# A change to a kernel

A Trainium2 kernel in raw Bass. Each change is traced through the code before it is run; then its result is given, and at the end why.

## The kernel

This version passes the check below. Parts that the changes do not touch are left out, as marked.

~~~python
from contextlib import ExitStack
import concourse.bass as bass
from concourse import mybir
F32 = mybir.dt.float32
BF16 = mybir.dt.bfloat16
I32 = mybir.dt.int32
ALU = mybir.AluOpType
ACT = mybir.ActivationFunctionType
X = mybir.AxisListType.X
P = 128
BIG = 1.0e30
NODE_BITS = 13
# ... lines 13 to 19 left out
        self.heads, self.rank, _ = q.shape
        self.hidden = w1.shape[1]
        self.experts0 = wd.shape[0]
        self.experts1, _, self.hidden1 = w1x.shape
        self.edges = edge_index.shape[1]
        self.nodes = self.rows * self.steps
        self.cols = self.nodes // P
        self.tiles = self.steps // P
        self.per_part = self.edges // P
        self.group_t = 64
# ... lines 30 to 33 left out
class Core:
    def __init__(self, nc, ctx):
        self.nc, self.ctx = nc, ctx
        self.sems = {}
    def sb(self, name, shape, dt=F32, ctx=None):
        return (ctx or self.ctx).enter_context(self.nc.sbuf_tensor(name, shape, dt))
    def ps(self, name, shape, ctx):
        return ctx.enter_context(self.nc.psum_tensor(name, shape, F32))
    def sem(self, name):
        assert name not in self.sems
        self.sems[name] = self.ctx.enter_context(self.nc.semaphore(name))
        return self.sems[name]
    def dram(self, name, shape, dt=F32):
        return self.nc.dram_tensor(name, shape, dt, kind="Internal").ap()
    def clear(self, sems, gathers=()):
        with self.nc.Block() as block:
            @block.sync
            def _(sp):
                for s in sems:
                    sp.sem_clear(s)
            @block.gpsimd
            def _(pool):
                for s in gathers:
                    pool.dma_reset(range(s.num, s.num + 1))
                    pool.sem_clear(s)
# ... lines 59 to 61 left out
def load_weights(core, s, m, w):
    nc = core.nc
    H, R, D = s.heads, s.rank, s.dim
# ... lines 65 to 68 left out
    sb = core.sb
# ... lines 70 to 86 left out
    m.w1x = sb("w1x", [D, n1, s.hidden1])
    m.b1x = sb("b1x", [P, n1])
    m.w2x = sb("w2x", [P, n1, D])
    m.b2x = sb("b2x", [P, n1, D])
    m.first_slot = sb("first_slot", [P, 8])
    m.minus_half = sb("minus_half", [P, s.cols])
    m.iota_t = sb("iota_t", [P, 8], I32)
    m.part_sign = sb("part_sign", [P, 1])
    m.query = sb("query", [P, s.rows, s.query_cols], I32)
    m.tok = sb("tok", [P, s.cols], I32)
# ... lines 97 to 102 left out
    with ExitStack() as ctx:
# ... lines 104 to 107 left out
        tok_in = sb("tok_in", [s.cols, P], I32, ctx)
        tok_f = sb("tok_f", [s.cols, P], F32, ctx)
        pidx = sb("pidx", [P, 1], I32, ctx)
        turn_ps = core.ps("turn_ps", [P, 8, 512], ctx)
        with nc.Block() as block:
            @block.sync
            def _(sp):
# ... lines 115 to 121 left out
                for i, a in enumerate((w["L1_ffn_att_src"], w["L1_ffn_att_dst"])):
                    sp.dma_start(att[:, i, :, :].rearrange("p a b -> p (a b)"),
                                 a.rearrange("(o h) e -> o (h e)", o=1).to_broadcast([D, 16])).then_inc(raw_in, 16)
# ... lines 125 to 129 left out
                sp.dma_start(m.w1x[:], w["L1_ffn_W1"].rearrange("e d f -> d e f")).then_inc(weights_in, 16)
                sp.dma_start(m.w2x[:], w["L1_ffn_W2"].rearrange("e f d -> f e d")).then_inc(weights_in, 16)
                rows = ((m.bg[:], w["L0_ffn_bg"]), (m.bgat[:], w["L1_ffn_b_gat"]), (m.gamma[:], w["L1_ffn_ln_gamma"]),
                        (m.beta[:], w["L1_ffn_ln_beta"]))
                for to, a in rows:
                    sp.dma_start(to, a.rearrange("(o n) -> o n", o=1).to_broadcast([P, a.shape[0]])).then_inc(weights_in, 16)
                for to, a in ((m.bd, w["L0_ffn_bd"]), (m.b2x, w["L1_ffn_b2"])):
                    sp.dma_start(to[:].rearrange("p e d -> p (e d)"),
                                 a.rearrange("(o e) d -> o (e d)", o=1).to_broadcast([P, a.shape[0] * D])).then_inc(weights_in, 16)
                with nc.allow_non_contiguous_dma(reason="bias columns, a few hundred elements"):
                    sp.dma_start(m.b1[:], w["L0_ffn_b1"].rearrange("(c p) -> p c", p=P)).then_inc(weights_in, 16)
                    sp.dma_start(m.b1x[:], w["L1_ffn_b1"].rearrange("e p -> p e")).then_inc(weights_in, 16)
                sp.wait_ge(weights_in, 16 * (6 + hc + 4 + 2 + 2 - 1))
            @block.gpsimd
            def _(pool):
                pool.memset(m.ident[:], 0.0)
                pool.memset(m.minus_half[:], -0.5)
                pool.iota(m.iota_t[:], [[-1, 8]], base=8, channel_multiplier=0)
                pool.iota(pidx[:], [[0, 1]], base=0, channel_multiplier=1)
                pool.iota(m.query[:], [[P * s.query_cols, s.rows], [P, s.query_cols]], base=0, channel_multiplier=1)
                pool.drain()
                pool.affine_select(out=m.ident[:], in_=m.ident[:], compare_op=ALU.not_equal, fill=1.0, base=0,
                                   pattern=[[-1, P]], channel_multiplier=1).then_inc(ident_made, 1)
            @block.tensor
            def _(pe):
                pe.wait_ge(ident_made, 1)
                pe.wait_ge(toks_float, 1)
                pe.wait_ge(raw_in, 16 * (2 * groups + 7))
                n = 0
                for i in range(2):
                    for g in range(groups):
                        pe.transpose(turn_ps[0:D, n, 0:P], qraw[:, i, g, :], m.ident[:]).then_inc(turned, 1)
                        n += 1
                for i in range(3):
                    pe.transpose(turn_ps[0:D, n, 0:D], raw1[:, i, :], m.ident[0:D, 0:D]).then_inc(turned, 1)
                    n += 1
                pe.transpose(turn_ps[:, n, 0:s.cols], tok_f[:], m.ident[0:s.cols, 0:s.cols]).then_inc(turned, 1)
            @block.vector
            def _(v):
                v.wait_ge(raw_in, 16 * (2 * groups + 7))
                v.tensor_copy(tok_f[:], tok_in[:]).then_inc(toks_float, 1)
                v.tensor_tensor(prod[:], att[:], m.wnode[:, 0:16].rearrange("p (h e) -> p h e", h=4)[:, None, :, :].to_broadcast([D, 2, 4, 4]), ALU.mult)
# ... lines 172 to 188 left out
                v.tensor_copy(m.tok[:], turn_ps[:, n, 0:s.cols])
def embed_and_sort(core, s, m, w):
    nc = core.nc
    D = s.dim
    parts = 125
    per = s.vocab // parts
    smooth = core.dram("smooth", [s.vocab, D])
    m.keys = core.dram("keys", [s.edges // 32, 32], I32)
    m.keys_before = core.dram("keys_before", [s.edges + P], I32)
    m.pivot_row = core.dram("pivot_row", [1, P], I32)
    m.pivots = core.dram("pivots", [P, 64], I32)
    m.h = core.sb("h", [P, s.cols, D])
    m.pivot1 = core.sb("pivot1", [P, P], I32)
    F = s.per_part
    table_in = core.sem("table_in")
    pair_summed = core.sem("pair_summed")
# ... lines 205 to 217 left out
    with ExitStack() as ctx:
        halo = core.sb("halo", [parts, per + 4, D], F32, ctx)
        pair = core.sb("pair", [parts, per, D], F32, ctx)
        acc = core.sb("acc", [parts, per, D], F32, ctx)
        ends = core.sb("ends", [P, 2, F], I32, ctx)
        buf = [core.sb(f"sort{i}", [P, F], F32, ctx) for i in range(2)]
        ibuf = [b[:].bitcast(I32) for b in buf]
        first = core.sb("first", [P, 64], F32, ctx)
        sentinel = core.sb("sentinel", [1, 1], I32, ctx)
        turn_ps = core.ps("sort_ps", [P, 4, 512], ctx)
        with nc.Block() as block:
            @block.sync
            def _(sp):
# ... lines 231 to 233 left out
                sp.dma_start(halo[1:parts, 0:2, :], rows[0:parts - 1, per - 2:per, :]).then_inc(table_in, 16)
                sp.dma_start(halo[0:parts - 1, per + 2:per + 4, :], rows[1:parts, 0:2, :]).then_inc(table_in, 16)
                for r in range(2):
                    sp.dma_start(halo[0:1, r, :], w["L0_tok_emb"][0:1, :]).then_inc(table_in, 16)
                    sp.dma_start(halo[parts - 1:parts, per + 2 + r, :], w["L0_tok_emb"][s.vocab - 1:s.vocab, :]).then_inc(table_in, 16)
                sp.wait_ge(smoothed, 1)
                sp.dma_start(smooth.rearrange("(p r) d -> p r d", p=parts), acc[:]).then_inc(smooth_out, 16)
                sp.wait_ge(sorted_, 1)
                sp.dma_start(m.keys.rearrange("(p b) f -> p (b f)", p=P), ibuf[0]).then_inc(keys_out, 16)
                sp.dma_start(m.keys_before[1:s.edges + 1].rearrange("(p f) -> p f", p=P), ibuf[0]).then_inc(keys_out, 16)
                sp.dma_start(m.keys_before[0:1].rearrange("(o n) -> o n", o=1), sentinel[:]).then_inc(keys_out, 16)
                sp.dma_start(m.pivots, first[:].bitcast(I32)).then_inc(keys_out, 16)
                with nc.allow_non_contiguous_dma(reason="one key a partition"):
                    sp.dma_start(m.pivot_row.rearrange("o p -> p o"), first[:, 0:1].bitcast(I32)).then_inc(pivot_in, 16)
                sp.wait_ge(pivot_in, 16)
                sp.dma_start(m.pivot1[:], m.pivot_row.to_broadcast([P, P])).then_inc(pivot_in, 16)
                sp.wait_ge(pivot_in, 32)
                sp.wait_ge(keys_out, 64)
            @block.gpsimd
            def _(pool):
                pool.wait_ge(table_in, 16 * 7)
                pool.tensor_tensor(pair[:], halo[:, 1:per + 1, :], halo[:, 3:per + 3, :], ALU.add).then_inc(pair_summed, 1)
                pool.wait_ge(smooth_out, 16)
                for c in range(s.cols):
                    gather(pool, m.h[:, c, :], smooth, m.tok[:, c:c + 1]).then_inc(tokens_in, 16)
                pool.wait_ge(tokens_in, 16 * s.cols)
            @block.tensor
            def _(pe):
                cur = 1
                for t in range(TURNS):
                    pe.wait_ge(ready_to_turn, t + 1)
                    if t:
                        pe.wait_ge(half_copied, 2 * t)
                    src = m.turn_src[t]
                    for k in range(16):
                        last = pe.transpose(turn_ps[:, k // 4, (k % 4) * P:(k % 4 + 1) * P],
                                            buf[src][:, k * P:(k + 1) * P], m.ident[:])
                    last.then_inc(turn_made, 1)
            @block.scalar
            def _(act):
                for t in range(TURNS):
                    act.wait_ge(turn_made, t + 1)
                    act.copy(buf[1 - m.turn_src[t]][:, F // 2:F], turn_ps[:, 2:4, :].rearrange("p a b -> p (a b)")).then_inc(half_copied, 1)
            @block.vector
            def _(v):
                v.memset(sentinel[:], 0)
                v.wait_ge(edges_in, 16)
                src, dst = ends[:, 0, :], ends[:, 1, :]
                v.tensor_scalar(ibuf[0], src, s.nodes - 1, None, ALU.is_ge)
                v.tensor_scalar(ibuf[1], dst, s.nodes, NODE_BITS + 1, ALU.bitwise_and, ALU.logical_shift_left)
                v.drain()
# ... lines 285 to 311 left out
                def turn():
                    t = state["turn"]
                    v.nop().then_inc(ready_to_turn, 1)
# ... lines 315 to 319 left out
                free_bits = F.bit_length() - 1
# ... lines 321 to 349 left out
                v.nop().then_inc(sorted_, 1)
def turn_sources(s):
    free_bits, part_bits, cur, out = s.per_part.bit_length() - 1, 7, 0, []
# ... lines 353 to 361 left out
class Attention:
    def __init__(self, core, s, tag, heads, rank, mem, ps):
        self.s, self.heads, self.rank, self.mem, self.ps = s, heads, rank, mem, ps
        sem = core.sem
# ... lines 366 to 376 left out
    def tensor(self, pe, qb, kb, qT, kT, values):
        s, T = self.s, self.s.tiles
        K = self.rank + 1
        half = s.steps // 2
        n_max = [0]
        def max_tile(h, c):
            for u in range(2):
# ... lines 384 to 386 left out
                pe.matmul(self.ps.lo[:, n % 2, :], qb(h)[:, c * P:(c + 1) * P], kb(h)[:, u * half:(u + 1) * half],
                          start=True, stop=True).then_inc(self.max_scored, 1)
                n_max[0] += 1
        def shift_row(h):
            pe.wait_ge(self.shift_ready, h + 1)
            for c in range(T):
                last = pe.matmul(self.ps.lo[0:1, c // 4, (c % 4) * P:(c % 4 + 1) * P], self.mem.shift[:, h % 2, c:c + 1],
                                 self.mem.ident[:], start=True, stop=True)
            last.then_inc(self.shift_turned, 1)
        def score(h, c):
# ... lines 397 to 401 left out
            for u in range(2):
                last = pe.matmul(self.ps.mid[:, n % 2, u * half:(u + 1) * half], kT(h)[0:K, c * P:(c + 1) * P],
                                 qT(h)[0:K, u * half:(u + 1) * half], start=True, stop=True)
            last.then_inc(self.scored, 1)
        def weigh(h, c):
# ... lines 407 to 410 left out
            for i in range(T):
                last = pe.matmul(self.ps.hi[:, i // 4, (i % 4) * 65:(i % 4 + 1) * 65],
                                 self.mem.probs[:, n % 3, i * P:(i + 1) * P], values(h, c),
                                 start=(c == 0 and i % 4 == 0), stop=(c == T - 1), skip_group_check=True)
            last.then_inc(self.weighted, 1)
# ... lines 416 to 435 left out
    def vector(self, v, qT, residual, scale):
# ... lines 437 to 448 left out
        def add(h):
# ... lines 450 to 462 left out
            v.nop().then_inc(self.head_added, 1)
# ... lines 464 to 470 left out
def tower(core, s, m, w):
    nc = core.nc
    T, D, H, R = s.tiles, s.dim, s.heads, s.rank
    half = s.steps // 2
# ... lines 475 to 477 left out
    NE = s.experts0
    QC = s.query_cols
    m.x4T = core.sb("x4T", [D, s.nodes])
    m.node = core.sb("node", [P, s.cols, 24])
    m.starts = core.sb("starts", [P, s.rows, QC])
    sem = core.sem
# ... lines 484 to 489 left out
    with ExitStack() as ctx:
        sb = lambda name, shape, dt=F32: core.sb("tw_" + name, shape, dt, ctx)
# ... lines 492 to 504 left out
        HT = qT[:, 2:2 + hc, :]
# ... lines 506 to 522 left out
        ps = Store()
        ps.lo = core.ps("lo", [P, 2, 512], ctx)
        ps.mid = core.ps("mid", [P, 2, 1024], ctx)
        ps.hi = core.ps("hi", [P, 2, 512], ctx)
        a0 = Attention(core, s, "a0", H, R, mem, ps)
        a1 = Attention(core, s, "a1", 1, D, mem, ps)
        with nc.Block() as block:
            @block.vector
            def _(v):
                v.memset(kT[R:R + 1, :, :], 1.0)
                v.memset(k1T[D:D + 1, :], 1.0)
                v.memset(V[:, :, :, 64:65], 1.0)
        with nc.Fori(0, s.rows) as b:
            cols = bass.ts(b, T)
            with nc.Block() as block:
                @block.gpsimd
                def _(pool):
                    def inverse_root(n):
                        pool.wait_ge(q["lnd"], n)
                        pool.drain()
                        pool.tensor_scalar(stat[:, 2, :], stat[:, 1, :], 1.0 / D, 1e-5, ALU.mult, ALU.add)
                        pool.drain()
                        pool.tensor_tensor(stat[:, 3, :], stat[:, 2, :], m.minus_half[:, 0:T], ALU.pow).then_inc(q["powed"], 1)
                    inverse_root(1)
                    pool.wait_ge(q["piv_ready"], 1)
                    for j in range(QC):
                        gather(pool, piv2[:, j, :], m.pivots, row_i[:, j:j + 1]).then_inc(piv_in, 16)
                    pool.wait_ge(q["blk_ready"], 1)
                    for j in range(QC):
                        gather(pool, blk[:, j, :], m.keys, blk_i[:, j:j + 1]).then_inc(blk_in, 16)
                    pool.wait_ge(piv_in, 16 * QC)
                    pool.wait_ge(blk_in, 16 * QC)
                    for n in range(2, 5):
                        inverse_root(n)
                @block.tensor
                def _(pe):
                    def turn(n, slot, free):
# ... lines 560 to 562 left out
                        for c in range(T):
                            last = pe.transpose(ps.mid[0:D, slot, c * P:(c + 1) * P], xln[:, c, :], m.ident[:])
                        last.then_inc(q["turned"], 1)
                    def wide(out, left, right):
                        for u in range(2):
                            last = pe.matmul(out[:, u * half:(u + 1) * half], left, right[:, u * half:(u + 1) * half],
# ... lines 569 to 594 left out
                    for c in range(T):
                        for k in range(hc):
                            last = pe.matmul(ps.lo[:, 0, c * NE:(c + 1) * NE], HT[:, k, c * P:(c + 1) * P], m.wg[:, k, :],
                                             start=(k == 0), stop=(k == hc - 1))
                    last.then_inc(q["gate_scored"], 1)
                    for c in range(T):
                        if c >= 2:
                            pe.wait_ge(q["routed_taken"], c - 1)
                        for k in range(hc):
                            last = pe.matmul(ps.hi[:, c % 2, :], HT[:, k, c * P:(c + 1) * P],
                                             m.wd[:, k, :, :].rearrange("p e d -> p (e d)"), start=(k == 0), stop=(k == hc - 1))
                        last.then_inc(q["routed_scored"], 1)
# ... lines 607 to 610 left out
                    for c in range(T):
                        last = pe.matmul(ps.hi[:, 0, c * D:(c + 1) * D], xT[:, c * P:(c + 1) * P], m.wv1T[:], start=True, stop=True)
                    last.then_inc(q["v_scored"], 1)
# ... lines 614 to 619 left out
                    for c in range(T):
                        last = pe.matmul(ps.hi[:, 0, c * 24:(c + 1) * 24], xT[:, c * P:(c + 1) * P], m.wnode[:], start=True, stop=True)
                    last.then_inc(q["nodes_scored"], 1)
                @block.scalar
                def _(act):
                    def take_turn(n):
                        act.wait_ge(q["turned"], n)
                        act.copy(xT[:], ps.mid[0:D, 0, :]).then_inc(q["turn_taken"], 1)
                    take_turn(1)
                    for n in range(2 * groups):
# ... lines 630 to 633 left out
                        act.copy(staged[:, n % 2, :], ps.mid[:, n % 2, :]).then_inc(q["staged"], 1)
                        act.drain()
                        for j in range(per // 2):
                            last = act.copy(to[0:R, per * (n // 2) + j, :], staged[R * j:R * j + R, n % 2, :])
                        last.then_inc(q["a_took"], 1)
# ... lines 639 to 641 left out
                    for c in range(hc):
                        act.wait_ge(q["hidden_scored"], c + 1)
                        act.activation(HT[:, c, :], ps.mid[:, c % 2, :], ACT.Gelu, bias=m.b1[:, c:c + 1]).then_inc(q["hidden_taken"], 1)
# ... lines 645 to 647 left out
                    for n, to in enumerate((q1T, k1T)):
                        act.wait_ge(q["projected"], 2 * groups + n + 1)
                        act.copy(to[0:D, :], ps.mid[0:D, 1 - n, :]).then_inc(q["staged"], 1)
# ... lines 651 to 655 left out
                def _(v):
                    res = m.h[:, cols, :]
                    def norm(n):
# ... lines 659 to 662 left out
                        v.tensor_tensor(xln[:], res, stat[:, 0, :, None].to_broadcast([P, T, D]), ALU.subtract)
# ... lines 664 to 668 left out
                        v.nop().then_inc(q["lnd"], 1)
                        v.wait_ge(q["powed"], n)
                        v.tensor_tensor(xln[:], xln[:], stat[:, 3, :, None].to_broadcast([P, T, D]), ALU.mult).then_inc(q["normed"], 1)
                    query = m.query[:, bass.ts(b, 1), :].rearrange("p a b -> p (a b)")
                    v.tensor_tensor(cmp[:], m.pivot1[:].bitcast(F32)[:, None, :].to_broadcast([P, QC, P]),
                                    query.bitcast(F32)[:, :, None].to_broadcast([P, QC, P]), ALU.is_lt)
# ... lines 675 to 681 left out
                    for n in range(2 * groups):
# ... lines 683 to 685 left out
                        for j in range(per // 2, per):
                            last = v.tensor_copy(to[0:R, per * (n // 2) + j, :], staged[R * j:R * j + R, n % 2, :])
                        last.then_inc(q["v_took"], 1)
# ... lines 689 to 692 left out
                    v.tensor_tensor(cmp[:, :, 0:64], piv2[:].bitcast(F32), query.bitcast(F32)[:, :, None].to_broadcast([P, QC, 64]), ALU.is_lt)
# ... lines 694 to 703 left out
                    v.tensor_tensor(cmp[:, :, 0:32], blk[:].bitcast(F32), query.bitcast(F32)[:, :, None].to_broadcast([P, QC, 32]), ALU.is_lt)
# ... lines 705 to 707 left out
                    v.scalar_tensor_tensor(m.starts[:, bass.ts(b, 1), :].rearrange("p a b -> p (a b)"), where[:, 1, :], 32.0,
# ... lines 709 to 711 left out
                    v.tensor_tensor(logit[:], ps.lo[:, 0, 0:T * NE].rearrange("p (c e) -> p c e", e=NE),
                                    m.bg[:, None, :].to_broadcast([P, T, NE]), ALU.add)
# ... lines 714 to 716 left out
                    v.tensor_tensor(logit[:], logit[:], small[:, 0, :, None].to_broadcast([P, T, NE]), ALU.subtract)
                    v.drain()
                    v.nop().then_inc(q["logits_ready"], 1)
# ... lines 720 to 724 left out
                    v.tensor_tensor(logit[:], logit[:], small[:, 1, :, None].to_broadcast([P, T, NE]), ALU.mult)
# ... lines 726 to 728 left out
                    v.tensor_tensor(gate[:], logit[:], small[:, 2, :, None].to_broadcast([P, T, NE]), ALU.is_equal)
                    v.drain()
                    v.tensor_tensor(gate[:], gate[:], m.first_slot[:, None, 0:NE].to_broadcast([P, T, NE]), ALU.mult)
# ... lines 732 to 734 left out
                    v.tensor_tensor(gate[:], gate[:], small[:, 3, :, None].to_broadcast([P, T, NE]), ALU.is_equal)
# ... lines 736 to 738 left out
                    for c in range(T):
# ... lines 740 to 742 left out
                        v.tensor_tensor(mixed[:, c % 2, :, :], mixed[:, c % 2, :, :], gate[:, c, :, None].to_broadcast([P, NE, D]), ALU.mult)
# ... lines 744 to 749 left out
                    for n, (to, of) in enumerate(((qb, q1T), (kb, k1T))):
                        v.wait_ge(q["staged"], 2 * groups + n + 1)
                        v.tensor_copy(to[0:D, 0, :], of[0:D, :]).then_inc(q["v_took"], 1)
# ... lines 753 to 757 left out
                    v.tensor_copy(m.node[:, cols, :], ps.hi[:, 0, 0:T * 24].rearrange("p (c f) -> p c f", f=24))
            core.clear(list(q.values()) + a0.sems + a1.sems, (piv_in, blk_in))
def node_tables(core, s, m):
    nc = core.nc
    C = s.cols
    m.table = core.dram("table", [s.nodes, 24])
    m.dst_table = core.dram("dst_table", [s.nodes, 4])
    start_line = core.dram("start_line", [s.rows * s.query_cols * P])
    m.dst_line = core.dram("dst_line", [s.edges, 4])
# ... lines 767 to 772 stand in the diff
    zeroed = sem("line_zeroed")
    starts_turned = sem("starts_turned")
    starts_placed = sem("starts_placed")
    starts_written = sem("starts_written")
    starts_read = sem("starts_read")
    runs_turned = sem("runs_turned")
    place_ready = sem("place_ready")
    scattered = sem("scattered")
    NQ = s.rows * s.query_cols
    with ExitStack() as ctx:
        sb = lambda name, shape, dt=F32: core.sb("nt_" + name, shape, dt, ctx)
        rows = sb("rows", [P, C, 24])
        zeros = sb("zeros", [P, 1024])
        startsT = sb("startsT", [P, 2, P])
        line = sb("line", [2 * C, 2, P])
        place = sb("place", [P, C])
        place_i = sb("place_i", [P, C], I32)
        empty = sb("empty", [P, C])
        ps = core.ps("nt_ps", [P, 4, 512], ctx)
        with nc.Block() as block:
            @block.vector
            def _(v):
                v.memset(zeros[:], 0.0).then_inc(rows_built, 1)
                heads = rows[:, :, 0:20].rearrange("p c (h f) -> p c h f", f=5)
                for h in range(4):
                    v.tensor_copy(rows[:, :, 5 * h:5 * h + 4], m.node[:, :, 4 * h:4 * h + 4])
                    v.memset(rows[:, :, 5 * h + 4:5 * h + 5], 1.0)
                v.tensor_copy(rows[:, :, 20:24], m.node[:, :, 16:20])
                v.drain()
                v.nop().then_inc(rows_built, 1)
# ... lines 803 to 806 left out
                v.tensor_copy(m.begin[:].rearrange("p i c -> p (i c)"), ps[:, 1, 0:2 * C])
                v.tensor_copy(m.after[:].rearrange("p i c -> p (i c)"), ps[:, 1, 2 * C:4 * C])
                v.drain()
                v.tensor_tensor(empty[:], m.begin[:, 0, :], m.after[:, 0, :], ALU.is_equal)
                v.drain()
# ... lines 812 to 817 stand in the diff
                pe.transpose(ps[:, 0, 0:P], flat[:, 0:P], m.ident[:])
                pe.transpose(ps[0:NQ - P, 0, P:2 * P], flat[:, P:NQ], m.ident[:]).then_inc(starts_turned, 1)
                pe.wait_ge(starts_read, 32)
                pe.transpose(ps[:, 1, 0:2 * C], line[:, 0, :], m.ident[:])
                pe.transpose(ps[:, 1, 2 * C:4 * C], line[:, 1, :], m.ident[:]).then_inc(runs_turned, 1)
            @block.sync
            def _(sp):
                sp.wait_ge(rows_built, 1)
                for i in range(8):
                    sp.dma_start(m.dst_line.rearrange("(i p r) f -> i p (r f)", i=8, p=P)[i], zeros[:]).then_inc(zeroed, 16)
                sp.wait_ge(rows_built, 2)
                sp.dma_start(m.table.rearrange("(c p) f -> p c f", p=P), rows[:]).then_inc(written, 16)
                sp.dma_start(m.dst_table.rearrange("(c p) f -> p c f", p=P), m.node[:, :, 20:24]).then_inc(written, 16)
                sp.wait_ge(starts_placed, 1)
                sp.dma_start(start_line[0:P * P].rearrange("(c p) -> c p", p=P), startsT[:, 0, :]).then_inc(starts_written, 16)
                sp.dma_start(start_line[P * P:NQ * P].rearrange("(c p) -> c p", p=P), startsT[0:NQ - P, 1, :]).then_inc(starts_written, 16)
                sp.wait_ge(starts_written, 32)
                sp.dma_start(line[:, 0, :], start_line[0:2 * s.nodes].rearrange("(c p) -> c p", p=P)).then_inc(starts_read, 16)
                sp.dma_start(line[:, 1, :], start_line[1:2 * s.nodes + 1].rearrange("(c p) -> c p", p=P)).then_inc(starts_read, 16)
                sp.wait_ge(written, 32)
                sp.dma_start(m.last_row[:], m.table[s.nodes - 1:s.nodes, :].to_broadcast([P, 24])).then_inc(written, 16)
                sp.wait_ge(written, 48)
            @block.gpsimd
            def _(pool):
                pool.wait_ge(place_ready, 1)
                pool.wait_ge(zeroed, 16 * 8)
                for c in range(C):
                    pool.indirect_dma_start(out=m.dst_line, out_offset=bass.IndirectOffsetOnAxis(ap=place_i[:, c:c + 1], axis=0),
                                            in_=m.node[:, c, 20:24], in_offset=None, bounds_check=s.edges - 1,
                                            oob_is_err=False).then_inc(scattered, 16)
                pool.wait_ge(scattered, 16 * C)
def edges(core, s, m, w):
    nc = core.nc
    TT, G = s.group_t, s.groups
    NX = s.experts1
    D = s.dim
    m.results = core.dram("results", [s.edges, 24])
    m.row_sum = core.sb("row_sum", [P, G, 20])
    m.row_max = core.sb("row_max", [P, G, 4])
    m.row_open = core.sb("row_open", [P, G])
    m.expert = core.sb("expert", [P, s.cols, NX, D])
    sem = core.sem
# ... lines 860 to 863 left out
    gathered = sem("ed_gathered")
    row_dst_in = sem("ed_row_dst_in")
# ... lines 866 to 868 left out
    hid_scored = sem("ed_hid_scored")
# ... lines 870 to 876 stand in the diff
        before = sb("before", [P, TT], I32)
        src = sb("src", [P, TT], I32)
        run = sb("run", [P, 2, TT], I32)
        row_dst = sb("row_dst", [P, 1], I32)
# ... lines 881 to 896 left out
        acc = sb("acc", [P, 20, TT])
# ... lines 898 to 907 stand in the diff
                    sp.dma_start(key[:], m.keys.rearrange("(g p a) f -> g p (a f)", g=G, p=P)[bass.ts(g, 1)].rearrange("o p t -> (o p) t")).then_inc(keys_in, 16)
                    sp.dma_start(before[:], m.keys_before[0:s.edges].rearrange("(g p t) -> g p t", g=G, p=P)[bass.ts(g, 1)].rearrange("o p t -> (o p) t")).then_inc(keys_in, 16)
                    sp.dma_start(fill[:], m.dst_line.rearrange("(g p t) f -> g p t f", g=G, p=P)[bass.ts(g, 1)].rearrange("o p t f -> (o p) t f")).then_inc(fills_in, 16)
                    sp.wait_ge(row_built, 1)
                    sp.dma_start(m.results.rearrange("(g p t) f -> g p t f", g=G, p=P)[bass.ts(g, 1)].rearrange("o p t f -> (o p) t f"), rowout[:]).then_inc(stored, 16)
                    sp.wait_ge(stored, 16)
                @block.gpsimd
                def _(pool):
                    pool.wait_ge(src_ready, 1)
                    gather(pool, row_fill[:], m.dst_table, row_dst[:]).then_inc(row_dst_in, 16)
                    for t in range(TT):
# ... lines 919 to 943 stand in the diff
                                   arg[:, 1, :, None, :].to_broadcast([P, 4, 5, TT]), ACT.Exp).then_inc(exped, 1)
                @block.vector
                def _(v):
                    v.wait_ge(keys_in, 32)
                    v.tensor_scalar(src[:], key[:], s.nodes - 1, None, ALU.bitwise_and)
                    v.tensor_scalar(run[:, 0, :], key[:], NODE_BITS, None, ALU.logical_shift_right)
                    v.tensor_scalar(run[:, 1, :], before[:], NODE_BITS, None, ALU.logical_shift_right)
# ... lines 951 to 953 left out
                    v.nop().then_inc(src_ready, 1)
# ... lines 955 to 959 left out
                    v.tensor_scalar(m.row_open[:, bass.ts(g, 1)], one[:, 0:1], -BIG, None, ALU.mult)
# ... lines 961 to 964 left out
                    v.tensor_copy(carry4[:], carry[:, None, :].to_broadcast([P, 4, TT]))
# ... lines 966 to 968 left out
                    v.tensor_scalar(reset[:], carry4[:], BIG, -BIG, ALU.mult, ALU.add)
                    v.wait_ge(row_dst_in, 16)
                    v.scalar_tensor_tensor(fillT[:, :, 0], row_fill[:], one[:, 1:2], fillT[:, :, 0], ALU.mult, ALU.add)
# ... lines 972 to 981 stand in the diff
                    v.scalar_tensor_tensor(flat(e), flat(z), 0.2, flat(z), ALU.mult, ALU.max)
# ... lines 983 to 991 left out
                    v.nop().then_inc(logits_ready, 1)
                    v.wait_ge(exped, 1)
                    v.tensor_tensor(msg[:].rearrange("p (h f) t -> p h f t", f=5),
                                    got[:, :, 0:20].rearrange("p t (h f) -> p h f t", f=5),
                                    weight[:, :, None, :].to_broadcast([P, 4, 5, TT]), ALU.mult)
# ... lines 997 to 1001 left out
                    v.tensor_copy(m.row_sum[:, bass.ts(g, 1), :], acc[:, :, TT - 1:TT].rearrange("p f o -> p o f"))
                    v.tensor_copy(m.row_max[:, bass.ts(g, 1), :], mx[:, :, TT - 1:TT].rearrange("p f o -> p o f"))
# ... lines 1004 to 1010 stand in the diff
    rows = G * P
    carried = core.dram("carried", [rows + 1, 24])
    sem = core.sem
# ... lines 1014 to 1030 left out
    with ExitStack() as ctx:
        sb = lambda name, shape, dt=F32: core.sb("fi_" + name, shape, dt, ctx)
        value = [sb(f"value{i}", [P, C, 24]) for i in range(2)]
        place = sb("place", [P, 3, C])
        place_i = sb("place_i", [P, 3, C], I32)
        with ExitStack() as ctx2:
            sb2 = lambda name, shape, dt=F32: core.sb("fi_" + name, shape, dt, ctx2)
            pack = sb2("pack", [P, G, 96])
            sums = m.x4T[0:20, 0:rows]
            maxs = m.x4T[0:20, rows:2 * rows]
            decay = sb2("decay", [20, rows])
            chain = sb2("chain", [20, rows])
            carry = sb2("carry", [P, G, 24])
# ... lines 1044 to 1047 left out
            rounds = G // per_round
            with nc.Block() as block:
                @block.sync
                def _(sp):
                    sp.wait_ge(carry_built, 1)
                    sp.dma_start(carried[0:1, :], zero[:]).then_inc(carry_out, 16)
                    sp.dma_start(carried[1:rows + 1, :].rearrange("(g p) f -> p g f", p=P), carry[:]).then_inc(carry_out, 16)
                    sp.wait_ge(carry_out, 32)
                @block.gpsimd
                def _(pool):
                    pool.wait_ge(place_ready, 1)
                    for c in range(C):
                        gather(pool, value[0][:, c, :], m.results, place_i[:, 0, c:c + 1]).then_inc(runs_in, 16)
                    pool.wait_ge(carry_out, 32)
                    for c in range(C):
                        gather(pool, value[1][:, c, :], carried, place_i[:, 1, c:c + 1]).then_inc(carries_in, 16)
                    pool.wait_ge(runs_in, 16 * C)
                    pool.wait_ge(carries_in, 16 * C)
                @block.tensor
                def _(pe):
                    pe.wait_ge(packed, 1)
                    for r in range(rounds):
                        if r >= 2:
                            pe.wait_ge(v_taken, r - 1)
                            pe.wait_ge(a_taken, r - 1)
                        for i in range(per_round):
                            last = pe.transpose(ps[0:96, 2 * (r % 2) + i // 4, (i % 4) * P:(i % 4 + 1) * P],
                                                pack[:, r * per_round + i, :], m.ident[:])
                        last.then_inc(turned, 1)
                    pe.wait_ge(chained, 1)
                    for i, of in enumerate((sums, chain)):
                        for g in range(G):
                            last = pe.transpose(ps_back[:, 2 * i + g // 16, (g % 16) * 20:(g % 16 + 1) * 20],
                                                of[:, g * P:(g + 1) * P], m.ident[0:20, 0:20])
                    last.then_inc(turned_back, 1)
                @block.scalar
                def _(act):
                    for r in range(rounds):
                        act.wait_ge(turned, r + 1)
                        act.wait_ge(v_taken, r + 1)
                        span = slice(r * per_round * P, (r + 1) * per_round * P)
                        bank = ps[:, 2 * (r % 2):2 * (r % 2) + 2, :].rearrange("p a b -> p (a b)")
                        act.copy(sums[:, span], bank[0:20, :]).then_inc(a_taken, 1)
                    act.wait_ge(exp_wanted, 1)
                    act.activation(maxs, maxs, ACT.Exp)
                    act.activation(decay[:], decay[:], ACT.Exp).then_inc(exped, 1)
                @block.vector
                def _(v):
# ... lines 1096 to 1100 left out
                    v.tensor_copy(pack[:, :, 0:20], m.row_sum[:])
                    v.tensor_copy(pack[:, :, 32:52].rearrange("p g (h f) -> p g h f", f=5), m.row_max[:, :, :, None].to_broadcast([P, G, 4, 5]))
                    v.tensor_copy(pack[:, :, 64:84], m.row_open[:, :, None].to_broadcast([P, G, 20]))
                    v.drain()
                    v.nop().then_inc(packed, 1)
                    v.tensor_scalar(place_i[:, 1, :], place_i[:, 0, :], TT.bit_length() - 1, None, ALU.logical_shift_right)
                    v.drain()
                    v.tensor_scalar(place_i[:, 2, :], place_i[:, 1, :], TT.bit_length() - 1, None, ALU.logical_shift_left)
                    v.nop().then_inc(place_ready, 1)
# ... lines 1110 to 1125 left out
                    v.nop().then_inc(exp_wanted, 1)
# ... lines 1127 to 1132 left out
                    v.nop().then_inc(chained, 1)
# ... lines 1134 to 1139 left out
                    v.nop().then_inc(carry_built, 1)
        logit = sb("logit", [P, 4, C, 4])
        mask = sb("mask", [P, 3, C])
        count = sb("count", [P, C])
# ... lines 1144 to 1153 left out
        last = sb("last", [P, 4, 5])
        chunk = 8
        mix = sb("mix", [P, chunk, D])
        with nc.Block() as block:
            @block.gpsimd
            def _(pool):
                pool.wait_ge(variance, 1)
                pool.drain()
                pool.tensor_scalar(stat[:, 2, :], stat[:, 1, :], 1.0 / 16, 1e-5, ALU.mult, ALU.add)
                pool.drain()
                pool.tensor_tensor(stat[:, 3, :], stat[:, 2, :], m.minus_half[:, 0:C], ALU.pow).then_inc(powed, 1)
            @block.scalar
            def _(act):
                act.wait_ge(exp_wanted, 2)
                act.activation(logit[:], logit[:], ACT.Exp).then_inc(exped, 1)
                act.wait_ge(exp_wanted, 3)
                act.activation(best[:, 2, :], best[:, 1, :], ACT.Exp).then_inc(exped, 1)
            @block.sync
            def _(sp):
                n_out = C // chunk
                rows_out = out.rearrange("b t d -> (b t) d").rearrange("(c p) d -> p c d", p=P)
                for i in range(n_out):
                    sp.wait_ge(out_ready, i + 1)
                    sp.dma_start(rows_out[:, i * chunk:(i + 1) * chunk, :], m.h[:, i * chunk:(i + 1) * chunk, :]).then_inc(out_stored, 16)
                sp.wait_ge(out_stored, 16 * n_out)
            @block.vector
            def _(v):
# ... lines 1181 to 1207 left out
                v.nop().then_inc(exp_wanted, 1)
# ... lines 1209 to 1244 left out
                v.nop().then_inc(variance, 1)
# ... lines 1246 to 1272 left out
                v.nop().then_inc(exp_wanted, 1)
# ... lines 1274 to 1284 left out
                for i in range(C // chunk):
                    cols = slice(i * chunk, (i + 1) * chunk)
# ... lines 1287 to 1291 left out
                    v.tensor_tensor(m.h[:, cols, :], m.h[:, cols, :], mix[:], ALU.add).then_inc(out_ready, 1)
def build(nc, w, out):
    with ExitStack() as ctx:
        core = Core(nc, ctx)
# ... lines 1296 to 1304 left out
def kernel(**inputs):
# ... lines 1306 to 1315 left out
    shape = tuple(inputs["x"].shape) + (inputs["L0_tok_emb"].shape[1],)
# ... lines 1317 to 1320 left out
~~~

## The check

Each version is built for the chip and then run in the instruction-level simulator with its race detector on. The run must end, and the outputs must be finite and agree with the reference within bounds. A version can fail by a data race, a semaphore race, a deadlock, NaN or inf, wrong values, a read of memory that it has not written, or a refusal by the build. The simulator fills memory that was never written with NaN and refuses most reads of bytes that still belong to an earlier tile.

## Change 1, to the kernel above

~~~diff
--- before.py
+++ after.py
@@ -767,6 +767,7 @@
     m.begin = core.sb("begin", [P, 2, C])
     m.after = core.sb("after", [P, 2, C])
     m.last_row = core.sb("last_row", [P, 24])
+    m.active = core.sb("active", [P, 1], I32)
     sem = core.sem
     rows_built = sem("rows_built")
     written = sem("tables_written")
@@ -812,6 +813,11 @@
                 v.scalar_tensor_tensor(place[:], empty[:], 2.0 * s.edges, m.begin[:, 0, :], ALU.mult, ALU.add)
                 v.drain()
                 v.tensor_copy(place_i[:], place[:]).then_inc(place_ready, 1)
+                v.tensor_copy(m.active[:], m.begin[:, 1, 0:1])
+                v.drain()
+                v.tensor_scalar(m.active[:], m.active[:], P * s.group_t - 1, None, ALU.add)
+                v.drain()
+                v.tensor_scalar(m.active[:], m.active[:], (P * s.group_t).bit_length() - 1, None, ALU.logical_shift_right)
             @block.tensor
             def _(pe):
                 flat = m.starts[:].rearrange("p b j -> p (b j)")
@@ -870,7 +876,10 @@
     hid_taken = sem("ed_hid_taken")
     exp_scored = sem("ed_exp_scored")
     tokens_copied = sem("ed_tokens_copied")
-    CPG = s.cols // G
+    base = 8
+    CPG = s.cols // base
+    half = CPG // 2
+    exp_taken = sem("ed_exp_taken")
     with ExitStack() as ctx:
         sb = lambda name, shape, dt=F32: core.sb("ed_" + name, shape, dt, ctx)
         key = sb("key", [P, TT], I32)
@@ -898,10 +907,10 @@
         rowout = sb("rowout", [P, TT, 24])
         one = sb("one", [P, 4])
         hidden_in = sb("hidden_in", [D, CPG * P])
-        hid = sb("hid", [P, NX, CPG * P])
+        hid = sb("hid", [P, 2, NX, half * P])
         ps_h = core.ps("ed_ps_h", [P, NX, 512], ctx)
-        ps_y = core.ps("ed_ps_y", [P, 2, 512], ctx)
-        with nc.Fori(0, G) as g:
+        ps_y = core.ps("ed_ps_y", [P, half, 512], ctx)
+        def round_(g, with_experts):
             with nc.Block() as block:
                 @block.sync
                 def _(sp):
@@ -919,25 +928,34 @@
                         gather(pool, got[:, t, :], m.table, src[:, t:t + 1]).then_inc(gathered, 16)
                     pool.wait_ge(row_dst_in, 16)
                     pool.wait_ge(gathered, 16 * TT)
-                @block.tensor
-                def _(pe):
-                    pe.wait_ge(tokens_copied, 1)
-                    for k in range(NX):
-                        last = pe.matmul(ps_h[:, k, 0:CPG * P], m.w1x[:, k, :], hidden_in[:], start=True, stop=True)
-                    last.then_inc(hid_scored, 1)
-                    pe.wait_ge(hid_taken, 1)
-                    for c in range(CPG):
-                        for k in range(NX):
-                            last = pe.matmul(ps_y[:, c, k * D:(k + 1) * D], hid[:, k, c * P:(c + 1) * P], m.w2x[:, k, :],
-                                             start=True, stop=True)
-                    last.then_inc(exp_scored, 1)
+                if with_experts:
+                    @block.tensor
+                    def _(pe):
+                        pe.wait_ge(tokens_copied, 1)
+                        for u in range(2):
+                            if u:
+                                pe.wait_ge(hid_taken, u)
+                            for k in range(NX):
+                                last = pe.matmul(ps_h[:, k, :], m.w1x[:, k, :], hidden_in[:, u * half * P:(u + 1) * half * P],
+                                                 start=True, stop=True)
+                            last.then_inc(hid_scored, 1)
+                            pe.wait_ge(hid_taken, u + 1)
+                            if u:
+                                pe.wait_ge(exp_taken, u)
+                            for c in range(half):
+                                for k in range(NX):
+                                    last = pe.matmul(ps_y[:, c, k * D:(k + 1) * D], hid[:, u, k, c * P:(c + 1) * P], m.w2x[:, k, :],
+                                                     start=True, stop=True)
+                            last.then_inc(exp_scored, 1)
                 @block.scalar
                 def _(act):
-                    act.copy(hidden_in[:], m.x4T[:, bass.ts(g, CPG * P)]).then_inc(tokens_copied, 1)
-                    act.wait_ge(hid_scored, 1)
-                    for k in range(NX):
-                        last = act.activation(hid[:, k, :], ps_h[:, k, 0:CPG * P], ACT.Gelu, bias=m.b1x[:, k:k + 1])
-                    last.then_inc(hid_taken, 1)
+                    if with_experts:
+                        act.copy(hidden_in[:], m.x4T[:, bass.ts(g, CPG * P)]).then_inc(tokens_copied, 1)
+                        for u in range(2):
+                            act.wait_ge(hid_scored, u + 1)
+                            for k in range(NX):
+                                last = act.activation(hid[:, u, k, :], ps_h[:, k, :], ACT.Gelu, bias=m.b1x[:, k:k + 1])
+                            last.then_inc(hid_taken, 1)
                     act.wait_ge(logits_ready, 1)
                     act.activation(weight[:], arg[:, 0], ACT.Exp)
                     act.activation(decay[:].rearrange("p (h f) t -> p h f t", f=5),
@@ -972,10 +990,13 @@
                     v.drain()
                     flat = lambda a: a[:].rearrange("p h t -> p (h t)")
                     v.tensor_tensor_scan(flat(dstT), flat(carry4), flat(fillT), 0.0, ALU.mult, ALU.add)
-                    v.wait_ge(exp_scored, 1)
-                    v.tensor_tensor(m.expert[:, bass.ts(g, CPG), :, :].rearrange("p c e d -> p c (e d)"), ps_y[:, :, 0:NX * D],
-                                    m.b2x[:].rearrange("p e d -> p (e d)")[:, None, :].to_broadcast([P, CPG, NX * D]), ALU.add)
-                    v.drain()
+                    if with_experts:
+                        for u in range(2):
+                            v.wait_ge(exp_scored, u + 1)
+                            v.tensor_tensor(m.expert[:, bass.ds(g * CPG + u * half, half), :, :].rearrange("p c e d -> p c (e d)"),
+                                            ps_y[:, :, 0:NX * D],
+                                            m.b2x[:].rearrange("p e d -> p (e d)")[:, None, :].to_broadcast([P, half, NX * D]), ALU.add).then_inc(exp_taken, 1)
+                        v.drain()
                     v.wait_ge(gathered, 16 * TT)
                     v.tensor_tensor(z[:], dstT[:], got[:, :, 20:24].rearrange("p t f -> p f t"), ALU.add)
                     v.drain()
@@ -1004,7 +1025,21 @@
                     v.drain()
                     v.nop().then_inc(row_built, 1)
             core.clear([keys_in, fills_in, stored, src_ready, logits_ready, exped, row_built, hid_scored,
-                        hid_taken, exp_scored, tokens_copied], (row_dst_in, gathered))
+                        hid_taken, exp_scored, exp_taken, tokens_copied], (row_dst_in, gathered))
+        with nc.Block() as block:
+            @block.vector
+            def _(v):
+                v.memset(m.row_sum[:], 0.0)
+                v.memset(m.row_max[:], -BIG)
+                v.memset(m.row_open[:], 0.0)
+        active = nc.values_load(m.active[0:1, 0:1], min_val=0, max_val=G,
+                                skip_runtime_bounds_check_because="a count of edges over the edges of a group")
+        with nc.Fori(0, base) as g:
+            round_(g, True)
+        with nc.Fori(base, G) as g:
+            with nc.If(g < active):
+                round_(g, False)
+            nc.end_ifs()
 def finish(core, s, m, w, out):
     nc = core.nc
     G, C, D, NX, TT = s.groups, s.cols, s.dim, s.experts1, s.group_t
~~~

### Trace

1. The hunks in order.
- H1: new SBUF tensor `m.active` [P, 1] int32.
- H2: three VectorE instructions after `place_ready`, writing `m.active` from `m.begin[:, 1, 0:1]`.
- H3: `base = 8`, `CPG = s.cols // 8`, `half`, new semaphore `exp_taken`.
- H4: `hid` becomes [P, 2, NX, half*P], `ps_y` becomes [P, half, 512]; the loop body becomes `round_`.
- H5: TensorE and ScalarE expert work in two halves `u`, only when `with_experts`.
- H6: the VectorE bias add in two halves, incrementing `exp_taken`.
- H7: `exp_taken` joins the clear; memsets of `row_sum`, `row_max`, `row_open`; `values_load`; a loop over 0..7 and a loop over 8..G-1 under `If(g < active)`.

2. Sizes. The sort transposes 16 blocks of P columns, so F = 2048 and edges = 262144. With TT = 64 a group holds 8192 edges, so G = 32. NODE_BITS = 13 gives nodes = 8192 and cols = 64; `line` [2C, ...] has 128 partitions, which agrees. CPG goes from 2 to 8, half = 4, half*P = 512. The `values` width 65 points to D = 64. NX is not printed; the old `ps_h` plus 2 banks fits 8, so NX ≤ 6.

3. PSUM. New total is NX + 4 banks. `m.w1x` is [D, n1, hidden1]; NX = 4 is assumed, but its value is not printed. With NX = 4 the total is exactly 8 of 8. Each `ps_h[:, k, :]` matmul writes 512 fp32 columns, one bank, the limit in the Trainium skill, "PSUM — Partial Sum Buffer". `ps_y[:, c, k*64:(k+1)*64]` ends at 256. Every matmul has start and stop, so nothing accumulates.

4. SBUF growth. `hidden_in` goes from 1 KiB to 4 KiB. `hid` goes from 4*256*4 = 4 KiB to 2*4*512*4 = 16 KiB. Growth is 15 KiB; the total cannot be formed, since lines 881 to 896 are left out.

5. H2 neighbours. `m.begin` was written before a `v.drain()`, and `empty` read it afterwards. The copy into `m.active` touches nothing the preceding `place_i` copy writes. The chain copy, drain, add, drain, shift is separated by drains, and the shift works in place. The add of 8191 runs in fp32 on values up to 270335, below 2^24, so it is exact. The shift is by 13 on int32 in and out.

6. Meaning of `active`. `m.begin` is the transpose of `line[:, 0, :]`: `begin[p, i, c] = start_line[(i*64 + c)*128 + p]`. So `begin[0, 1, 0] = start_line[8192]`, the start for query 8192. `m.query` holds b*P*QC + j*P + p, and the flattening `startsT` keeps that linear index. Keys carry `dst & nodes` shifted up by 14 and `src >= nodes-1` flags, which puts classes of special edges after the ordinary destinations 0..8191. Query 8192 thus counts the ordinary edges, and active = ceil(count / 8192) ≤ 32. Only partition 0 is loaded, and partition 0 is the right entry. The key construction in lines 285 to 311 is left out.

7. TensorE and ScalarE handshakes, one trip. u=0: PE waits `tokens_copied`≥1, writes `ps_h`, `hid_scored`=1. ACT waits 1, writes `hid[:,0]`, `hid_taken`=1. PE waits 1, writes `ps_y`, `exp_scored`=1. u=1: PE waits `hid_taken`≥1 before rewriting `ps_h`, closing the write after read. `hid_scored`=2, ACT writes `hid[:,1]`, separate from `hid[:,0]`, `hid_taken`=2. PE waits 2 and `exp_taken`≥1 before rewriting `ps_y`. VectorE's first add raises `exp_taken`=1 after `exp_scored`≥1, which PE reaches without VectorE. No cycle arises. The increment on the last matmul is sound, since the Trainium skill, "TensorE: Matmul & The Clock Gate", states that matmuls complete in program order. `ps_h` and `ps_y` occupy different banks.

8. Can a wait be met by two increments? Each semaphore is raised by one engine in order, and every value is waited in step. `exp_taken` reaches 2 with no waiter for 2; the increment sits on an engine instruction followed by `v.drain()` inside the block, before `core.clear` in the next block resets it to 0.

9. Indices. g=0: `x4T` columns 0..1023, `expert` columns 0..3 and 4..7. g=4: columns 4096..5119, expert 32..39. g=7: 7168..8191, expert 56..63. All 64 columns of `m.expert` are written in the first loop, whatever `active` is. `hid[:, u, k, c*P:]` token u*512 + c*128 + p maps to column g*8 + u*4 + c, matching the destination.

10. Rounds without experts. Removed waits: `tokens_copied`, `hid_scored`, `hid_taken`, `exp_scored`, `exp_taken`, all with their increments. The `v.drain()` also moves under `if with_experts`. Then `tensor_tensor_scan` writes `flat(dstT)`, and the next VectorE engine instruction is `v.tensor_tensor(z[:], dstT[:], ...)`. Between them stands only `v.wait_ge(gathered, 16 * TT)`, a wait on the GpSimd gathers that says nothing of the scan's completion. Does queue order cover it? The Trainium skill, "VectorE: DVE Perf Modes", warns that a same-engine read after write without a semaphore reads stale data, and that the per-op pipeline drain does not make it safe. In the first loop the drain remains; in the second it is gone. The read of `dstT` is unordered with its write at g = 8.

11. Is g = 8 run? It needs active > 8, more than 65536 ordinary edges out of 262144. `edge_index` is a separate input whose range is not shown. The node count 8192 and masks such as `dst & nodes` suggest a range somewhat beyond 8192. With both ends drawn from 0..16383, about a quarter of edges, near 65536, are ordinary: this matches `base = 8` and leaves active at 8 or 9. If active is 8, the second loop never runs its body, and the race of step 10 is never executed. If destinations or sources are mostly in range, active is well above 8.

12. Skipped groups. `m.results` rows for groups ≥ active stay unwritten. `finish` gathers `value[0]` from `m.results` with `place_i[:, 0, :]`, whose construction is left out; `m.begin` holds a second class i = 1 starting at exactly the first skipped region. If `place` uses it, NaN or an unwritten read follows, but the lines are not shown. The memsets give `row_sum` 0, `row_max` -BIG and `row_open` 0 for skipped groups, in a block ahead of the loops; in `finish` these are packed, and what is made of `row_max` and `row_open` in left-out lines goes through Exp.

13. `values_load` reads `m.active`, written in the `node_tables` block, with one further block in between. How the builder orders the load is not shown.

14. Weighing. The one fault on printed lines is the lost drain between the scan and the `z` add, certain on every schedule once a round without experts runs. It comes before anything in `finish`. The uncertainty is whether active exceeds 8; if not, the outcome rests on left-out lines and a pass is possible. The forecast is a data race on `dstT` at g = 8.

Verdict before the run: it fails with a data race (chance of passing: 30 in 100).

### Result

The version failed with a data race.

~~~text
RaceCondition: Single-core race (core 0)
READ(ed_dstT) without proper synchronization with prior op WRITE(ed_dstT) which is DVE instruction #3126, but this READ is only synchronized with DVE instructions through #3125.
Prior Instruction I-4855 : DVE TensorScalarPtr out=[dt.float32@ed_dstT_set:[[256, 128], [1, 256]]] in=[dt.float32@ed_carry4_set:[[256, 128], [1, 256]], 0, dt.float32@ed_fillT_set:[[256, 128], [1, 256]]] op0=AluOpType.mult reverse0=False op1=AluOpType.add reverse1=False apply_transpose=False is_tensor_scalar_addr=False is_scalar_tensor_tensor=True is_tensor_tensor_scan=True negate_second_output=False 
Current Instruction I-4857 : DVE TensorTensor wait:S[ed_gathered]>=1024 out=[dt.float32@ed_z_set:[[256, 128], [1, 256]]] in=[dt.float32@ed_dstT_set:[[256, 128], [1, 256]], dt.float32@ed_got_set+20:[[1536, 128], [1, 4], [24, 64]]] op=AluOpType.add 
~~~

## Trying a fix

Step 10 found this fault: the message's READ of `ed_dstT` is I-4857, the `z` add, which waits only on `S[ed_gathered]>=1024` (16 * 64); the WRITE is the scan I-4855, DVE instruction #3126. A repair must put a `v.drain()` between them when `with_experts` is false.

~~~diff
--- before.py
+++ after.py
@@ -997,5 +997,5 @@
                                             ps_y[:, :, 0:NX * D],
                                             m.b2x[:].rearrange("p e d -> p (e d)")[:, None, :].to_broadcast([P, half, NX * D]), ALU.add).then_inc(exp_taken, 1)
-                        v.drain()
+                    v.drain()
                     v.wait_ge(gathered, 16 * TT)
                     v.tensor_tensor(z[:], dstT[:], got[:, :, 20:24].rearrange("p t f -> p f t"), ALU.add)
~~~

With the drain outside `if with_experts`, both kinds of round complete the scan before `z` reads `dstT`; rounds with experts keep the same order as before. No semaphore count or memory total changes. The remaining risk is a second fault so far hidden: `finish` may gather rows of `m.results` that skipped groups never wrote, or the combination over groups may mishandle the memset values. Those lines are left out, so a pass is likely but not certain. Chance of passing: 77 in 100.

The patched version passed the check.

The pass confirms that the drain orders the scan before the `z` add; the patched version was not run on a chip. It cures the fault and gives up nothing of the change. "A repair must put a `v.drain()` between them" is too strong: a semaphore raised by the scan and waited for before the add would do too.

## Why change 1 failed

The Trainium skill, "VectorE: DVE Perf Modes", gives the rule: neither queue order nor the per-instruction pipeline flush makes a same-engine read after write safe. Before the change, the unconditional `v.drain()` after the bias add protected these lines in every round. Unordered reads of this kind returned stale data on a chip; this pair was not run there, and a long wait for the gathers could hide it.

The trace in hindsight. Step 10 decided it. One detail of step 12 is false and did not affect the verdict: by step 6 the class i = 1 starts at the count of ordinary edges, so it begins inside the last active group unless that count is a multiple of 8192, not exactly at the first skipped region.

Step 11 guessed the range of `edge_index`, and its doubt lowered the confidence. The result settles it: a round without experts ran, so `active` exceeded 8. Steps 3 and 4 assumed NX = 4 and left space open; the build accepted the memory.

Steps 6, 12 and 13 rested on left-out lines or on the builder. The patched version ran through `finish` and passed, so on the check's inputs neither the skipped rows of `m.results`, nor the memset values, nor the load of `active` spoiled the outputs. That does not show the skipping right for other inputs.

To carry over. When a stretch of one engine's code is put under a condition, check whether a `drain()` or wait moved in with it that also ordered the instructions before and after the stretch. Read the path with the condition false and look for a write followed by its read with nothing between them that waits for the write.
